# A change to a kernel

A Trainium2 kernel in Tile for eight cores. Each change is traced through the code before it is run; then its result is given, and at the end why.

## The inputs

From the reference program:

~~~python
kernel_name = 'mk_vit_tower_cls_d1_tok_img256_r4_722f26'
~~~

The reference program's inputs, by name, type and shape, before any split over the cores:

~~~text
x: bfloat16 [4, 64, 128, 64]
cls_tok: bfloat16 [1, 1, 64]
L0_tok_W: bfloat16 [64, 1152]
L0_attn_Wq: bfloat16 [64, 64]
L0_attn_bq: bfloat16 [64]
L0_attn_Wk: bfloat16 [64, 64]
L0_attn_bk: bfloat16 [64]
L0_attn_Wv: bfloat16 [64, 64]
L0_attn_bv: bfloat16 [64]
L0_attn_beta: bfloat16 [2]
L0_ffn_Wg: bfloat16 [64, 8]
L0_ffn_bg: bfloat16 [8]
L0_ffn_W1: bfloat16 [8, 64, 256]
L0_ffn_b1: bfloat16 [8, 256]
L0_ffn_W2: bfloat16 [8, 256, 64]
L0_ffn_b2: bfloat16 [8, 64]
~~~

## The kernel

This version passes the check below.

~~~python
import math
import ml_dtypes
import numpy as np
import concourse.bass as bass
import concourse.tile as tile
from concourse import mybir
BF = mybir.dt.bfloat16
F32 = mybir.dt.float32
ALU = mybir.AluOpType
ACT = mybir.ActivationFunctionType
AX = mybir.AxisListType
EPS = 1e-5
SCALES = (24.0, 720.0)
C_ID, C_AVG, C_CEN, C_I2, C_BSEL, C_END = 0, 128, 256, 320, 384, 512
LOGIT_BOUND = 60.0
def input_shard_spec():
    return {"x": (("core_a", "core_b"), None, None, None)}
def _bf(a):
    return np.ascontiguousarray(a.astype(ml_dtypes.bfloat16))
def _dft():
    c = np.zeros((36, 32))
    t = np.arange(16)
    rows = [np.cos(2 * np.pi * f * t / 16) / 4 for f in range(9)]
    rows += [-np.sin(2 * np.pi * f * t / 16) / 4 * (0 < f < 8) for f in range(9)]
    for q in range(2):
        for f in range(18):
            for jh in range(2):
                for h in range(2):
                    for j in range(4):
                        c[q * 18 + f, q * 16 + jh * 8 + j * 2 + h] = rows[f][8 * h + 4 * jh + j]
    return _bf(c)
def _consts():
    c = np.zeros((128, C_END))
    c[:, C_ID:C_ID + 128] = np.eye(128)
    c[:, C_AVG:C_AVG + 128] = np.kron(np.eye(2), np.ones((64, 64)) / 64.0)
    cen = np.eye(64) - np.ones((64, 64)) / 64.0
    c[:, C_CEN:C_CEN + 64] = np.concatenate([cen, cen], 0)
    c[:, C_I2:C_I2 + 64] = np.concatenate([np.eye(64), np.eye(64)], 0)
    for p in (65, 66):
        c[0, C_BSEL + p] = 1
    for p in (67, 68):
        c[1, C_BSEL + p] = 1
    return _bf(c)
def _trig(pos, first):
    pos = np.asarray(pos, np.float64)
    r = [np.full(pos.shape, first)]
    for T in SCALES:
        r += [np.cos(2 * np.pi * pos / T), np.sin(2 * np.pi * pos / T)]
    return np.stack(r)
def _tables():
    col = np.arange(512)
    nh, k, v = col // 256, (col // 64) % 4, col % 64
    out = []
    for half in range(2):
        own = 1 + v * 16 + half * 8 + nh * 4 + k
        oth = 1 + v * 16 + (1 - half) * 8 + nh * 4 + k
        out.append(np.concatenate([_trig(np.concatenate([own, [0], oth]), 1.0),
                                   _trig(np.concatenate([own, [0]]), 0.0)], 1))
    return _bf(np.stack(out))
def _sel():
    s = np.zeros((2, 128, 2), np.float32)
    s[0, :, 0] = 1.0
    s[1, :, 1] = 1.0
    return s
def kernel(tc: tile.TileContext, ins: dict, outs: list) -> None:
    nc = tc.nc
    out = outs[0]
    x = ins["x"]
    pe, dve, act, pool, sp = nc.tensor, nc.vector, nc.scalar, nc.gpsimd, nc.sync
    fdr = nc.inline_tensor(_dft(), name="dftc")
    cdr = nc.inline_tensor(_consts(), name="cst")
    tdr = nc.inline_tensor(_tables(), name="trig")
    sdr = nc.inline_tensor(_sel(), name="stab")
    with (
        tc.sbuf_pool(name="sb", bufs=1) as sb,
        tc.sbuf_pool(name="wk", bufs=2) as wk,
        tc.psum_pool(name="pb", bufs=2) as pb,
        tc.psum_pool(name="ps", bufs=3) as ps,
        tc.psum_pool(name="pa", bufs=1) as pa,
        tc.manual_schedule(),
    ):
        def big():
            return pb.tile([128, 1024], F32, tag="big", name="big")
        def small():
            return ps.tile([128, 512], F32, tag="small", name="small")
        def acc():
            return pa.tile([128, 512], F32, tag="acc", name="acc")
        row = lambda d: d.rearrange("(o p) -> o p", o=1)
        col = lambda d: d.rearrange("(p o) -> p o", o=1)
        act.preload_act_table_set("natural_log_exp_and_others")
        wf = sb.tile([36, 32, 64], BF, name="wf")
        dft = sb.tile([36, 32], BF, name="dft")
        cst = sb.tile([128, C_END], BF, name="cst")
        wq = sb.tile([64, 64], BF, name="wq")
        wkt = sb.tile([64, 64], BF, name="wkt")
        for q in range(2):
            act.dma_start(out=wf[q * 18:q * 18 + 18],
                          in_=ins["L0_tok_W"][q * 32:q * 32 + 32, :].rearrange("i (f c) -> f i c", c=64))
        half_s = sp.partition_id() % 2
        beta = sb.tile([2, 1], BF, name="beta")
        xt = [sb.tile([128, 8, 4, 64], BF, name=f"xt{g}") for g in range(2)]
        xh = x[0].rearrange("c (hf m jh j) v -> hf jh c m (j v)", hf=2, jh=2, j=4)
        own_src = xh[bass.ds(half_s, 1)].rearrange("a jh c m f -> (a jh) c m f")
        oth_src = xh[bass.ds(1 - half_s, 1)].rearrange("a jh c m f -> (a jh) c m f")
        def xload(g, src):
            for jh in range(2):
                sp.dma_start(out=xt[g][jh * 64:jh * 64 + 64].rearrange("p m j v -> p m (j v)"), in_=src[jh])
        w1 = sb.tile([128, 8, 256], BF, name="w1")
        w2 = sb.tile([128, 8, 2, 64], BF, name="w2")
        xn2 = sb.tile([128, 5, 128], BF, name="xn2")
        vc = sb.tile([128, 128], BF, name="vc")
        half2 = sb.tile([128, 64], BF, name="half2")
        xn2t = sb.tile([128, 640], BF, name="xn2t")
        qt = sb.tile([128, 514], BF, name="qt")
        kt = sb.tile([128, 1026], BF, name="kt")
        warm = sb.tile([128, 512], BF, name="warm")
        dve.memset(warm[:], 0.0)
        dve.memset(kt[64:128, :], 0.0)
        dve.memset(w1[64:128].rearrange("p e h -> p (e h)"), 0.0)
        dve.memset(qt[64:128, :], 0.0)
        xload(0, own_src)
        half_row = lambda t, c0, c1: t[bass.ds(half_s, 1), :, c0:c1].rearrange("a r c -> (a r) c")
        sel = sb.tile([128, 2], F32, name="sel")
        tq = sb.tile([69, 513], BF, name="tq")
        sp.dma_start(out=sel[:], in_=half_row(sdr, 0, 2))
        sp.dma_start(out=cst[:], in_=cdr[:, :])
        xload(1, oth_src)
        sp.dma_start(out=tq[64:69, :], in_=half_row(tdr, 1025, 1538))
        sp.dma_start(out=kt[64:69, 0:1025], in_=half_row(tdr, 0, 1025))
        sp.dma_start(out=w1[0:64], in_=ins["L0_ffn_W1"][:, :, :].rearrange("e d h -> d e h"))
        sp.dma_start(out=w1[64:65].rearrange("p e h -> p (e h)"),
                     in_=ins["L0_ffn_b1"][:, :].rearrange("(o e) h -> o (e h)", o=1))
        sp.dma_start(out=w2[:].rearrange("p e c d -> p e (c d)"),
                     in_=ins["L0_ffn_W2"][:, :, :].rearrange("e (p c) d -> p e (c d)", c=2))
        padt = sb.tile([64, 64], BF, name="padt")
        blk8 = sb.tile([64, 8, 64], BF, name="blk8")
        et = [sb.tile([128, 4, 64], BF, name=f"et{g}") for g in range(2)]
        etp = [sb.tile([128, 64], BF, name=f"etp{g}") for g in range(2)]
        ut = [[sb.tile([128, 257], BF, name=f"ut{g}{nh}") for nh in range(2)] for g in range(2)]
        wvv = sb.tile([64, 64], BF, name="wvv")
        bq = sb.tile([64, 1], BF, name="bq")
        wva = sb.tile([69, 65], BF, name="wva")
        clsb = sb.tile([128, 64], BF, name="clsb")
        wg = sb.tile([128, 8], BF, name="wg")
        b2 = sb.tile([128, 64], BF, name="b2")
        pool.dma_start(out=dft[:], in_=fdr[:, :])
        pool.dma_start(out=beta[:], in_=col(ins["L0_attn_beta"][:]))
        pool.dma_start(out=wq[:], in_=ins["L0_attn_Wq"][:, :])
        pool.dma_start(out=wkt[:], in_=ins["L0_attn_Wk"][:, :])
        pool.dma_start(out=padt[:], in_=x[0, :, 127, :])
        pool.dma_start(out=blk8[:].rearrange("p j v -> p (j v)"), in_=x[0, :, 64:72, :].rearrange("c j v -> c (j v)"))
        pool.dma_start(out=bq[:], in_=col(ins["L0_attn_bq"][:]))
        pool.dma_start(out=ut[0][1][0:64, 256:257], in_=col(ins["cls_tok"][0, 0]))
        pool.dma_start(out=wvv[:], in_=ins["L0_attn_Wv"][:, :])
        halfrow = sb.tile([1, 128], BF, name="halfrow")
        eps = sb.tile([128, 1], F32, name="eps")
        mhalf = sb.tile([128, 4], F32, name="mhalf")
        auw = sb.tile([64, 66], BF, name="auw")
        onec = sb.tile([64, 1], F32, name="onec")
        dve.memset(eps[:], EPS)
        dve.memset(halfrow[:], 0.5)
        dve.memset(onec[:], 1.0)
        dve.memset(mhalf[:], -0.5)
        dve.memset(auw[:], 0.0)
        dve.memset(wg[:], 0.0)
        dve.memset(b2[:], 0.0)
        dve.memset(ut[0][0][:, 256:257], 0.0)
        dve.memset(ut[0][1][64:128, 256:257], 0.0)
        dve.memset(wva[:], 0.0)
        dve.memset(wva[64:65, 64:65], 1.0)
        pool.dma_start(out=wva[64:65, 0:64], in_=row(ins["L0_attn_bv"][:]))
        pool.dma_start(out=clsb[:], in_=ins["cls_tok"][0].to_broadcast([128, 64]))
        pool.dma_start(out=wg[0:64], in_=ins["L0_ffn_Wg"][:, :])
        pool.dma_start(out=wg[64:65], in_=row(ins["L0_ffn_bg"][:]))
        pool.dma_start(out=b2[0:8, :], in_=ins["L0_ffn_b2"][:, :])
        ops = [acc()]
        def fill(n, cols=512, dst=None):
            for _ in range(n):
                pe.matmul((ops[0] if dst is None else dst)[:, 0:cols], lhsT=warm[:, 0:128], rhs=warm[:, 0:cols], start=True, stop=True,
                          skip_group_check=True)
        fill(6)
        wps = [small(), small()]
        weff = sb.tile([128, 4, 128], BF, name="weff")
        wdst = weff[:].rearrange("p j (h q i i2) -> p i2 (j h) q i", h=2, q=2, i2=2)
        for b in range(2):
            for i in range(8):
                ii = 2 * (8 * b + i)
                pe.matmul(wps[b][:, i * 32:i * 32 + 32], lhsT=wf[:, ii:ii + 2, :].rearrange("p a c -> p (a c)"),
                          rhs=dft[:], start=True, stop=True)
        fill(3)
        for b in range(2):
            wsrc = wps[b][:, 0:256].rearrange("p (i q jh t) -> p jh t q i", i=8, q=2, jh=2)
            for i2 in range(2):
                for jh in range(2):
                    d = wdst[jh * 64:jh * 64 + 64, i2, :, :, 8 * b:8 * b + 8]
                    s_ = wsrc[i2 * 64:i2 * 64 + 64, jh]
                    if b:
                        act.copy(d, s_)
                    else:
                        dve.tensor_copy(d, s_)
        sa = auw[:, 0:64]
        uq = sb.tile([128, 2], F32, name="uq")
        ausq = sb.tile([64, 66], F32, name="ausq")
        aus = sb.tile([64, 1], F32, name="aus")
        flag = sb.tile([1, 1], mybir.dt.int32, name="flag")
        dve.tensor_scalar(auw[0:2, 65:66], beta[:], math.sqrt(2.0) / 64.0, None, ALU.mult)
        def conv(g, u, part):
            for j in range(4):
                s = dict(start=(j == 0), stop=(j == 3))
                if part == 0:
                    pe.matmul(u[0][:, 0:320], lhsT=weff[:, j, :], rhs=xt[g][:, 0:5, j, :], **s)
                elif part == 1:
                    pe.matmul(u[1][:, 0:256], lhsT=weff[:, j, :], rhs=xt[g][:, 4:8, j, :], **s)
                else:
                    pe.matmul(u[1][:, 256:320], lhsT=weff[:, j, :], rhs=et[g][:, j, :], start=(j == 0), stop=False)
                    pe.matmul(u[1][:, 256:320], lhsT=weff[:, j, :], rhs=etp[g][:], start=False, stop=(j == 3))
        def tok_copy(g, u, nh, r):
            p = slice(r * 64, r * 64 + 64)
            (act.copy if nh == 0 or (g and r == 0) else dve.tensor_copy)(ut[g][nh][p, 0:256], u[nh][p, r * 64:r * 64 + 256])
        def edge(g):
            for jh in range(2):
                p = slice(jh * 64, jh * 64 + 64)
                dve.tensor_scalar(etp[g][p, :], padt[:], sel[0:64, 1 - g:2 - g], None, ALU.mult)
                dve.tensor_scalar(et[g][p].rearrange("p j v -> p (j v)"),
                                  blk8[:, jh * 4:jh * 4 + 4, :].rearrange("p j v -> p (j v)"), sel[0:64, g:g + 1], None,
                                  ALU.mult)
        W = (257, 256)
        sq = [sb.tile([128, W[g]], BF, name=f"sq{g}") for g in range(2)]
        rstd = [sb.tile([128, W[g]], F32, name=f"rstd{g}") for g in range(2)]
        K0 = (0, 513)
        def center(g, hc):
            for r in range(2):
                pe.matmul(hc[r * 64:r * 64 + 64, 0:W[g]], lhsT=cst[:, C_CEN:C_CEN + 64],
                          rhs=ut[g][r][:, 0:W[g]], start=True, stop=True)
        def square(g, hc):
            act.activation(sq[g][:], hc[:, 0:W[g]], ACT.Square)
        def average(g, var):
            pe.matmul(var[:, 0:W[g]], lhsT=cst[:, C_AVG:C_AVG + 128], rhs=sq[g][:], start=True, stop=True)
        def rms(g, var):
            act.activation(rstd[g][:], var[:, 0:W[g]], ACT.Ln, bias=eps[:])
            act.activation(rstd[g][:], rstd[g][:], ACT.Exp, scale=-0.5)
        def scale(g, hc):
            dve.tensor_tensor(kt[0:64, K0[g]:K0[g] + 256], hc[0:64, 0:256], rstd[g][0:64, 0:256], ALU.mult)
            dve.tensor_tensor(kt[0:64, K0[g] + 256:K0[g] + 256 + W[g]], hc[64:128, 0:W[g]], rstd[g][64:128, :], ALU.mult)
        edge(0)
        u0 = [big(), big()]
        for part in range(3):
            conv(0, u0, part)
        aps = small()
        pe.matmul(aps[0:64, 0:64], lhsT=wq[:], rhs=wkt[:], start=True, stop=True)
        pe.matmul(aps[0:64, 64:65], lhsT=wkt[:], rhs=bq[:], start=True, stop=True)
        for nh in range(2):
            for r in range(2):
                tok_copy(0, u0, nh, r)
        dve.tensor_scalar(sa, aps[0:64, 0:64], 0.125, None, ALU.mult)
        dve.tensor_scalar(auw[:, 64:65], aps[0:64, 64:65], 1.0 / 64.0, None, ALU.mult)
        act.activation(ausq[:], auw[:], ACT.Square, accum_out=aus[:])
        hc0 = small()
        center(0, hc0)
        pe.matmul(aps[0:1, 66:67], lhsT=aus[:], rhs=onec[:], start=True, stop=True)
        pe.matmul(aps[:, 65:66], lhsT=cst[0:2, C_BSEL:C_BSEL + 128], rhs=beta[:], start=True, stop=True)
        square(0, hc0)
        dve.tensor_scalar(flag[:], aps[0:1, 66:67], LOGIT_BOUND ** 2 / (3.0 * 64.0 ** 2), None, ALU.is_le)
        var0 = small()
        average(0, var0)
        safe = nc.values_load(flag[0:1, 0:1], engines=[mybir.EngineType.PE, mybir.EngineType.Activation,
                                                       mybir.EngineType.DVE])
        rms(0, var0)
        edge(1)
        dve.tensor_scalar(uq[0:64, 0:1], aps[0:64, 64:65], 0.125, None, ALU.mult)
        dve.tensor_copy(uq[64:69, 1:2], aps[64:69, 65:66])
        u1 = [big(), big()]
        conv(1, u1, 0)
        wvp = ps.tile([64, 64], BF, tag="small", name="wvp")
        pe.transpose(wvp[:], wvv[:], cst[0:64, C_ID:C_ID + 64])
        conv(1, u1, 1)
        conv(1, u1, 2)
        dve.tensor_copy(wva[0:64, 0:64], wvp[:])
        dve.tensor_scalar(qt[64:69, 0:513], tq[64:69, :], uq[64:69, 1:2], None, ALU.mult)
        fill(1, 256)
        tok_copy(1, u1, 0, 0)
        tok_copy(1, u1, 0, 1)
        tok_copy(1, u1, 1, 0)
        scale(0, hc0)
        tok_copy(1, u1, 1, 1)
        g0, g1 = small(), small()
        pe.matmul(g0[0:64, 0:256], lhsT=sa, rhs=kt[0:64, 0:256], start=True, stop=True)
        pe.matmul(g1[0:64, 0:257], lhsT=sa, rhs=kt[0:64, 256:513], start=True, stop=True)
        act.activation(qt[0:64, 0:256], g0[0:64, 0:256], ACT.Identity, bias=uq[0:64, 0:1])
        dve.tensor_scalar(qt[0:64, 256:513], g1[0:64, 0:257], uq[0:64, 0:1], None, ALU.add)
        hc1 = small()
        center(1, hc1)
        square(1, hc1)
        def maxima():
            var = small()
            average(1, var)
            rms(1, var)
            scale(1, hc1)
            neg = sb.tile([128, 128], BF, name="neg")
            dve.tensor_scalar(neg[:], cst[:, C_ID:C_ID + 128], -1.0, None, ALU.mult)
            mxr = sb.tile([128, 4], F32, name="mxr")
            mxb = sb.tile([128, 4], BF, name="mxb")
            lastp = small()
            for k in range(4):
                s = big()
                qs = slice(k * 128, k * 128 + 128)
                pe.matmul(s[:, 0:512], lhsT=qt[:, qs], rhs=kt[:, 0:512], start=True, stop=True)
                pe.matmul(s[:, 512:1024], lhsT=qt[:, qs], rhs=kt[:, 512:1024], start=True, stop=True)
                pe.matmul(lastp[:, k:k + 1], lhsT=qt[:, qs], rhs=kt[:, 1024:1025], start=True, stop=True)
                dve.reduce_max(mxr[:, k:k + 1], s[:], AX.X)
            dve.tensor_tensor(mxb[:], mxr[:], lastp[:, 0:4], ALU.max)
            s = big()
            pe.matmul(s[0:1, 0:512], lhsT=qt[:, 512:513], rhs=kt[:, 0:512], start=True, stop=True)
            pe.matmul(s[0:1, 512:1024], lhsT=qt[:, 512:513], rhs=kt[:, 512:1024], start=True, stop=True)
            pe.matmul(lastp[0:1, 4:5], lhsT=qt[:, 512:513], rhs=kt[:, 1024:1025], start=True, stop=True)
            cmx = sb.tile([1, 1], F32, name="cmx")
            dve.reduce_max(cmx[:], s[0:1, :], AX.X)
            dve.tensor_tensor(cmx[:], cmx[:], lastp[0:1, 4:5], ALU.max)
            mrp = small()
            for k in range(4):
                pe.matmul(mrp[64:65, k * 128:k * 128 + 128], lhsT=mxb[:, k:k + 1], rhs=neg[:], start=True, stop=True)
            dve.tensor_copy(qt[64:65, 0:512], mrp[64:65, :])
            dve.tensor_scalar(qt[64:65, 512:513], cmx[:], -1.0, None, ALU.mult)
        with tc.If(safe == 0):
            maxima()
        vsb = sb.tile([128, 8, 65], BF, name="vsb")
        kcol = [j * 128 if j < 4 else j * 128 + 1 for j in range(8)]
        def values(g):
            vps = small()
            for j in range(4):
                c0 = kcol[g * 4 + j]
                pe.matmul(vps[:, j * 65:j * 65 + 65], lhsT=kt[0:69, c0:c0 + 128], rhs=wva[:], start=True, stop=True)
            dve.tensor_copy(vsb[:, g * 4:g * 4 + 4].rearrange("p j d -> p (j d)"), vps[:, 0:260])
        qv = qt[:, 0:512].rearrange("p (nh k v) -> p k nh v", nh=2, k=4)
        def scores(hf, g, parts=1):
            s = big()
            p = wk.tile([128, 4, 256], BF, name=f"p{hf}{g}", bufs=1)
            for j in range(4):
                c0 = kcol[g * 4 + j]
                pe.matmul(s[:, j * 256:j * 256 + 256], lhsT=kt[:, c0:c0 + 128], rhs=qv[:, 2 * hf:2 * hf + 2],
                          start=True, stop=True)
                if (j + 1) % (4 // parts) == 0:
                    a = j + 1 - 4 // parts
                    act.activation(p[:, a:j + 1].rearrange("p a b -> p (a b)"), s[:, a * 256:j * 256 + 256], ACT.Exp)
            return p
        def pv(hf, g, p):
            for kk in range(2):
                for j in range(4):
                    pe.matmul(ops[hf][:, kk * 65:kk * 65 + 65], lhsT=p[:, j, kk * 128:kk * 128 + 128],
                              rhs=vsb[:, g * 4 + j, :], start=(g == 0 and j == 0 and kk == 0), stop=(g == 1 and j == 3),
                              skip_group_check=True)
        ktcb = sb.tile([69, 128], BF, name="ktcb")
        wtb = sb.tile([128, 5, 128], BF, name="wtb")
        pool.memset(xn2[:], 0.0)
        pool.memset(xn2[:, :, 64:65], 1.0)
        pool.memset(wtb[:], 0.0)
        pq = sb.tile([128, 9], BF, name="pq")
        pool.memset(pq[:], 0.0)
        pool.memset(vc[:], 0.0)
        pool.tensor_copy(ktcb[:], kt[0:69, 512:513].to_broadcast([69, 128]))
        half = sb.tile([128, 128], BF, name="half")
        pool.tensor_scalar(half[:], cst[:, C_ID:C_ID + 128], 0.5, None, ALU.mult)
        h2 = sb.tile([128, 5, 64], F32, name="h2")
        mine = sb.tile([128, 5, 64], BF, name="mine")
        wts = sb.tile([128, 5, 8], F32, name="wts")
        mv = [sb.tile([128, 3, 2], F32, name=f"mv{hf}") for hf in range(2)]
        vcb = sb.tile([128, 65], BF, name="vcb")
        pc = sb.tile([128, 4], F32, name="pc")
        dg = [sb.tile([128, 128], BF, name=f"dg{k}") for k in range(4)]
        hres = sb.tile([128, 4, 64], F32, name="hres")
        def cls_key():
            cps = small()
            for k in range(4):
                for nh in range(2):
                    c0 = nh * 256 + k * 64
                    pe.matmul(cps[nh * 64:nh * 64 + 64, 65 + k:66 + k], lhsT=qt[:, c0:c0 + 64], rhs=kt[:, 512:513],
                              start=True, stop=True)
            pe.matmul(cps[:, 0:65], lhsT=ktcb[:], rhs=wva[:], start=True, stop=True)
            act.activation(pc[:], cps[:, 65:69], ACT.Exp)
            return cps
        def cls_diag(cps):
            dve.tensor_copy(vcb[:], cps[:, 0:65])
            for k in range(2):
                dve.tensor_scalar(dg[k][:], cst[:, C_ID:C_ID + 128], pc[:, k:k + 1], None, ALU.mult)
            for k in range(2, 4):
                pool.tensor_scalar(dg[k][:], cst[:, C_ID:C_ID + 128], pc[:, k:k + 1], None, ALU.mult)
        def pv_cls(hf):
            for kk in range(2):
                pe.matmul(ops[hf][:, kk * 65:kk * 65 + 65], lhsT=dg[2 * hf + kk][:], rhs=vcb[:], start=False, stop=False,
                          skip_group_check=True)
        def residual():
            hrp = small()
            for k in range(4):
                for nh in range(2):
                    pe.matmul(hrp[nh * 64:nh * 64 + 64, k * 64:k * 64 + 64], lhsT=ut[0][nh][:, k * 64:k * 64 + 64],
                              rhs=cst[:, C_I2:C_I2 + 64], start=True, stop=True)
            dve.tensor_copy(hres[:].rearrange("p k d -> p (k d)"), hrp[:, 0:256])
        pt = {}
        var1 = small()
        average(1, var1)
        rms(1, var1)
        cps = cls_key()
        pt[0, 0] = scores(0, 0)
        pt[1, 0] = scores(1, 0)
        scale(1, hc1)
        values(0)
        cls_diag(cps)
        pool.tensor_scalar(half2[:], cst[:, C_I2:C_I2 + 64], 0.5, None, ALU.mult)
        pool.memset(mine[:, 0, :], 0.0)
        residual()
        pt[0, 1] = scores(0, 1)
        values(1)
        pv(0, 0, pt[0, 0])
        pv_cls(0)
        pt[1, 1] = scores(1, 1)
        ops.append(small())
        pv(1, 0, pt[1, 0])
        pv(0, 1, pt[0, 1])
        cq = small()
        for j in range(8):
            pe.matmul(cq[:, j:j + 1], lhsT=kt[0:69, kcol[j]:kcol[j] + 128], rhs=qt[0:69, 512:513], start=True, stop=True)
        pe.matmul(cq[:, 8:9], lhsT=ktcb[:], rhs=qt[0:69, 512:513], start=True, stop=True)
        act.activation(pq[:, 0:8], cq[:, 0:8], ACT.Exp)
        act.activation(pq[0:1, 8:9], cq[0:1, 8:9], ACT.Exp)
        pv_cls(1)
        st = [sb.tile([128, 3, 6], F32, name=f"st{hf}") for hf in range(2)]
        def ln2(hf, between=None):
            ov = ops[hf][:, 0:130].rearrange("p (k d) -> p k d", k=2)
            rinv = sb.tile([128, 3], F32, name=f"rinv{hf}")
            dve.reciprocal(rinv[:, 0:2], ov[:, :, 64])
            if hf:
                dve.reciprocal(rinv[:, 2:3], cq[:, 128:129])
            for i in range(2):
                dve.scalar_tensor_tensor(h2[:, 2 * hf + i, :], ov[:, i, 0:64], rinv[:, i:i + 1], hres[:, 2 * hf + i, :],
                                         ALU.mult, ALU.add)
                if i == 0 and between:
                    between()
            if hf:
                dve.scalar_tensor_tensor(h2[:, 4, :], cq[:, 64:128], rinv[:, 2:3], clsb[:], ALU.mult, ALU.add)
        def ln2_stats(hf):
            for i in range(2 + hf):
                dve.bn_stats(st[hf][:, i, :], h2[:, 2 * hf + i, :])
            for i in range(2 + hf):
                dve.bn_aggr(mv[hf][:, i, :], st[hf][:, i, :])
        def ln2_rstd(hf):
            n = 2 + hf
            rs = sb.tile([128, 3], F32, name=f"rs{hf}")
            if hf == 0:
                act.activation(rs[:, 0:n], mv[hf][:, 0:n, 1], ACT.Ln, bias=eps[:])
                act.activation(rs[:, 0:n], rs[:, 0:n], ACT.Exp, scale=-0.5)
            else:
                dve.tensor_scalar(rs[:, 0:n], mv[hf][:, 0:n, 1], EPS, None, ALU.add)
                pool.tensor_tensor(rs[:, 0:n], rs[:, 0:n], mhalf[:, 0:n], ALU.pow)
            return rs
        def ln2_apply(hf, rs):
            m = mv[hf]
            for i in range(2 + hf):
                dve.tensor_scalar(xn2[:, 2 * hf + i, 0:64], h2[:, 2 * hf + i, :], m[:, i, 0:1], rs[:, i:i + 1],
                                  ALU.subtract, ALU.mult)
        def ln2_turn(hf):
            tp = ps.tile([128, 512], BF, tag="small", name="tp")
            for i in range(3 if hf else 2):
                pe.transpose(tp[:, i * 128:i * 128 + 128], xn2[:, 2 * hf + i, :], cst[:, C_ID:C_ID + 128])
            w = 384 if hf else 256
            def out_copy():
                dve.tensor_copy(xn2t[:, hf * 256:hf * 256 + w], tp[:, 0:w])
            return out_copy
        def gate(hf):
            n = 3 if hf else 2
            lg = small()
            for i in range(n):
                c0 = (2 * hf + i) * 128
                pe.matmul(lg[:, i * 8:i * 8 + 8], lhsT=xn2t[:, c0:c0 + 128], rhs=wg[:], start=True, stop=True)
            lgv = lg[:, 0:n * 8].rearrange("p (n e) -> p n e", e=8)
            m8 = sb.tile([128, 3, 8], F32, name=f"m8{hf}")
            for i in range(n):
                dve.max(m8[:, i, :], lg[:, i * 8:i * 8 + 8])
            sm = sb.tile([128, 3], F32, name=f"sm{hf}")
            dve.tensor_tensor(sm[:, 0:n], m8[:, 0:n, 0], m8[:, 0:n, 1], ALU.add)
            dd = sb.tile([128, 3, 8], F32, name=f"dd{hf}")
            dve.scalar_tensor_tensor(dd[:, 0:n], sm[:, 0:n].unsqueeze(2).to_broadcast([128, n, 8]), -0.5, lgv,
                                     ALU.mult, ALU.add)
            mk = sb.tile([128, 3, 8], F32, name=f"mk{hf}")
            dve.tensor_tensor(mk[:, 0:n], lgv, m8[:, 0:n, 1:2].to_broadcast([128, n, 8]), ALU.is_ge)
            return dd, mk, n
        def gate_tanh(hf, dd, mk, n):
            th = sb.tile([128, 3, 8], F32, name=f"th{hf}")
            act.activation(th[:, 0:n], dd[:, 0:n], ACT.Tanh)
            return th, mk, n
        def gate_wts(hf, th, mk, n):
            dve.scalar_tensor_tensor(wts[:, 2 * hf:2 * hf + n], th[:, 0:n], 1.0, mk[:, 0:n], ALU.add, ALU.mult)
            dve.tensor_copy(wtb[:, 2 * hf:2 * hf + n, 0:8], wts[:, 2 * hf:2 * hf + n])
        def gate_weights(hf):
            wp = small()
            wt = sb.tile([128, 257], BF, name=f"wt{hf}")
            for i in range(2):
                pe.matmul(wp[:, 1 + i * 128:i * 128 + 129], lhsT=wtb[:, 2 * hf + i, :], rhs=half[:], start=True, stop=True)
            if hf:
                pe.matmul(wp[:, 0:1], lhsT=wtb[:, 4, :], rhs=half[:, 0:1], start=True, stop=True)
            dve.tensor_copy(wt[:, 1 - hf:257], wp[:, 1 - hf:257])
            return wt
        class Experts:
            def __init__(self, hf):
                self.hf, self.cols = hf, slice(hf * 256, hf * 256 + 256)
                self.z = sb.tile([128, 2, 8, 64], BF, name=f"z{hf}")
                self.s = sb.tile([128, 4, 2, 64], BF, name=f"s{hf}")
                self.hb = {}
                self.f = None if hf else acc()
                self.last = 2 if hf else 3
            def fill(self, n):
                for _ in range(n):
                    pe.matmul(self.f[:, 128:512], lhsT=warm[:, 0:128], rhs=warm[:, 0:384], start=True, stop=True,
                              skip_group_check=True)
            def up(self, ep, hp=None):
                hp = big() if hp is None else hp
                for i in range(4):
                    e, c = ep * 2 + i // 2, i % 2
                    pe.matmul(hp[:, i * 256:i * 256 + 256], lhsT=w1[:, e, c::2], rhs=xn2t[:, self.cols],
                              start=True, stop=True)
                hb = wk.tile([128, 4, 256], BF, name="hb", bufs=5)
                act.activation(hb[:].rearrange("p a b -> p (a b)"), hp[:], ACT.Gelu)
                self.hb[ep] = hb
            def down(self, ep):
                hf, hb = self.hf, self.hb[ep]
                y = small()
                yv = y[:, 0:256].rearrange("p (k e d) -> p k e d", k=2, e=2)
                for i in range(4):
                    e, c = ep * 2 + i // 2, i % 2
                    for kk in range(2):
                        pe.matmul(yv[:, kk, i // 2, :], lhsT=hb[:, i, kk * 128:kk * 128 + 128], rhs=w2[:, e, c, :],
                                  start=(i == 0 and kk == 0), stop=(c == 1), skip_group_check=True)
                es = slice(ep * 2, ep * 2 + 2)
                def weigh(pair=True):
                    dve.tensor_tensor(self.z[:, :, es, :], yv,
                                      wts[:, 2 * hf:2 * hf + 2, es].unsqueeze(3).to_broadcast([128, 2, 2, 64]), ALU.mult)
                    if pair:
                        pool.tensor_tensor(self.s[:, ep], self.z[:, :, ep * 2, :], self.z[:, :, ep * 2 + 1, :], ALU.add)
                return weigh
            def fv(self):
                return self.f[:, 0:128].rearrange("p (k d) -> p k d", k=2)
            def add(self, ep, pair=True):
                self.f = acc() if self.f is None else self.f
                for a in [self.s[:, ep]] if pair else [self.z[:, :, ep * 2, :], self.z[:, :, ep * 2 + 1, :]]:
                    pe.matmul(self.fv(), lhsT=half[:], rhs=a, start=(ep == 0), stop=(ep == self.last),
                              skip_group_check=True)
                if ep == 3:
                    hf = self.hf
                    dve.tensor_tensor(mine[:, 2 * hf + 1:2 * hf + 3, :], self.fv(), h2[:, 2 * hf:2 * hf + 2, :], ALU.add)
            def last_up(self):
                hp = big()
                for i in range(4):
                    pe.matmul(hp[:, i * 256:i * 256 + 256], lhsT=w1[:, 6 + i // 2, i % 2::2], rhs=xn2t[:, self.cols],
                              start=True, stop=True)
                self.wh = sb.tile([128, 2, 8], F32, name="wh")
                pool.tensor_scalar(self.wh[:], wts[:, 2 * self.hf:2 * self.hf + 2, :], 0.5, None, ALU.mult)
                self.hl = []
                for i in range(2):
                    hb = wk.tile([128, 2, 256], BF, name=f"hl{i}", bufs=1)
                    act.activation(hb[:].rearrange("p a b -> p (a b)"), hp[:, i * 512:i * 512 + 512], ACT.Gelu)
                    self.hl.append(hb)
            def residual(self):
                hf = self.hf
                self.r = sb.tile([128, 2, 64], F32, name=f"r{hf}")
                dve.tensor_tensor(self.r[:], self.fv(), h2[:, 2 * hf:2 * hf + 2, :], ALU.add)
            def last_down(self):
                hf = self.hf
                for i in range(2):
                    y = small()
                    for c in range(2):
                        for kk in range(2):
                            pe.matmul(y[:, kk * 64:kk * 64 + 64], lhsT=self.hl[i][:, c, kk * 128:kk * 128 + 128],
                                      rhs=w2[:, 6 + i, c, :], start=(c == 0 and kk == 0), stop=(c == 1),
                                      skip_group_check=True)
                    dst = mine[:, 2 * hf + 1:2 * hf + 3, :] if i else self.r
                    for kk in range(2):
                        dve.scalar_tensor_tensor(dst[:, kk, :], y[:, kk * 64:kk * 64 + 64], self.wh[:, kk, 6 + i:7 + i],
                                                 self.r[:, kk, :], ALU.mult, ALU.add)
            def bias(self, wt):
                for kk in range(2):
                    pe.matmul(self.f[:, kk * 64:kk * 64 + 64], lhsT=wt[:, 1 + kk * 128:kk * 128 + 129], rhs=b2[:],
                              start=False, stop=False, skip_group_check=True)
        def cls_up():
            hp = small()
            for i in range(16):
                pe.matmul(hp[:, i:i + 1], lhsT=w1[:, i // 2, i % 2::2], rhs=xn2t[:, 512:513], start=True, stop=True)
            hcb = sb.tile([128, 16], BF, name="hcb")
            return hcb, lambda: act.activation(hcb[:], hp[:, 0:16], ACT.Gelu)
        def cls_down(hcb):
            hw = sb.tile([128, 8, 2], BF, name="hw")
            dve.tensor_tensor(hw[:], hcb[:].rearrange("p (e c) -> p e c", c=2),
                              wts[:, 4, :].unsqueeze(2).to_broadcast([128, 8, 2]), ALU.mult)
            fc = small()
            for e in range(8):
                pe.matmul(fc[:, 0:2], lhsT=w2[:, e].rearrange("p c d -> p (c d)"), rhs=hw[:, e, :], start=(e == 0),
                          stop=(e == 7))
            for c in range(2):
                dve.tensor_copy(vc[c * 64:c * 64 + 64, 0:1], fc[c * 64:c * 64 + 64, c:c + 1])
        def cls_out(wt):
            fr = small()
            pe.matmul(fr[:, 0:64], lhsT=wt[:, 0:128], rhs=b2[:], start=True, stop=False)
            pe.matmul(fr[:, 0:64], lhsT=vc[:], rhs=half2[:], start=False, stop=True)
            dve.tensor_tensor(mine[0:1, 0, :], fr[0:1, 0:64], h2[0:1, 4, :], ALU.add)
        ln2(0)
        ln2_stats(0)
        rs0 = ln2_rstd(0)
        pv(1, 1, pt[1, 1])
        for j in range(8):
            pe.matmul(cq[:, 64:129], lhsT=pq[:, j:j + 1].to_broadcast([128, 128]), rhs=vsb[:, j, :], start=(j == 0), stop=False)
        pe.matmul(cq[:, 64:129], lhsT=pq[:, 8:9].to_broadcast([128, 128]), rhs=vcb[:], start=False, stop=True)
        x0 = Experts(0)
        hp0 = big()
        fill(4, dst=hp0)
        ln2_apply(0, rs0)
        turn0 = ln2_turn(0)
        ln2(1, turn0)
        ln2_stats(1)
        rs1 = ln2_rstd(1)
        x0.up(0, hp0)
        gt0 = gate(0)
        x0.up(1)
        ln2_apply(1, rs1)
        gate_wts(0, *gate_tanh(0, *gt0))
        x0.fill(2)
        x0.up(2)
        z0 = x0.down(0)
        ln2_turn(1)()
        z0()
        x0.up(3)
        gt1 = gate(1)
        th1 = gate_tanh(1, *gt1)
        x1 = Experts(1)
        x1.up(0)
        x0.down(1)()
        gate_wts(1, *th1)
        gw0 = gate_weights(0)
        x1.up(1)
        x0.down(2)()
        gw1 = gate_weights(1)
        x1.up(2)
        x0.down(3)()
        hcb, cls_gelu = cls_up()
        cls_gelu()
        x1.last_up()
        x1.down(0)()
        for ep in range(3):
            x0.add(ep)
        x0.bias(gw0)
        x0.add(3)
        x1.down(1)()
        cls_down(hcb)
        x1.down(2)(False)
        x1.add(0)
        x1.bias(gw1)
        cls_out(gw1)
        x1.add(1)
        every = sb.tile([128, 8, 5, 64], BF, name="every")
        with tc.collective(replica_groups=[list(range(8))], shared_outs=[every[:]], sems=2) as cc:
            def send(sem, k0, k1):
                cc.remote_dma_broadcast_einops(every[:, :, k0:k1, :].rearrange("p r k d -> p r (k d)"),
                                               mine[:, k0:k1, :].rearrange("p k d -> p (k d)"),
                                               remote_sem=sem, repeat="R p f -> S p R f")
            send(cc.sems[0], 0, 3)
            x1.add(2, False)
            x1.residual()
            x1.last_down()
            send(cc.sems[1], 3, 5)
            for sem in cc.sems:
                cc.wait_inc(sem, 16, acquire=[every[:]])
        ov = out[:, 1:1025, :].rearrange("b (v hf nh k) d -> hf nh v b (k d)", hf=2, nh=2, k=4)
        ev = every[:, :, 1:5, :].rearrange("p (b hf) k d -> p hf b (k d)", hf=2)
        for nh in range(2):
            for hf, eng in enumerate((pool, act if nh else sp)):
                eng.dma_start(out=ov[hf, nh], in_=ev[nh * 64:nh * 64 + 64, hf])
        sp.dma_start(out=out[:, 0, :].rearrange("(o b) d -> o b d", o=1), in_=every[0:1, 0:8:2, 0, :])
~~~

## The check

Each version is built for the chip and then run in the instruction-level simulator with its race detector on. The run must end, and the outputs must be finite and agree with the reference within bounds. A version can fail by a data race, a semaphore race, a deadlock, NaN or inf, wrong values, a read of memory that it has not written, or a refusal by the build. The simulator fills memory that was never written with NaN and refuses most reads of bytes that still belong to an earlier tile. Tile gives a tile its slot at its first write; tiles of one tag take their slots in the order in which the code first writes them, while other ready work may be reordered; a deadlock over slots is found when the kernel is built.

## Change 1, to the kernel above

~~~diff
--- before.py
+++ after.py
@@ -331,13 +331,13 @@
                 c0 = kcol[g * 4 + j]
                 pe.matmul(vps[:, j * 65:j * 65 + 65], lhsT=kt[0:69, c0:c0 + 128], rhs=wva[:], start=True, stop=True)
             dve.tensor_copy(vsb[:, g * 4:g * 4 + 4].rearrange("p j d -> p (j d)"), vps[:, 0:260])
-        qv = qt[:, 0:512].rearrange("p (nh k v) -> p k nh v", nh=2, k=4)
+        qv = qt[:, 0:512].rearrange("p (nh k2 kk v) -> p nh kk k2 v", nh=2, k2=2, kk=2)
         def scores(hf, g, parts=1):
             s = big()
             p = wk.tile([128, 4, 256], BF, name=f"p{hf}{g}", bufs=1)
             for j in range(4):
                 c0 = kcol[g * 4 + j]
-                pe.matmul(s[:, j * 256:j * 256 + 256], lhsT=kt[:, c0:c0 + 128], rhs=qv[:, 2 * hf:2 * hf + 2],
+                pe.matmul(s[:, j * 256:j * 256 + 256], lhsT=kt[:, c0:c0 + 128], rhs=qv[:, hf],
                           start=True, stop=True)
                 if (j + 1) % (4 // parts) == 0:
                     a = j + 1 - 4 // parts
@@ -361,7 +361,8 @@
         half = sb.tile([128, 128], BF, name="half")
         pool.tensor_scalar(half[:], cst[:, C_ID:C_ID + 128], 0.5, None, ALU.mult)
         h2 = sb.tile([128, 5, 64], F32, name="h2")
-        mine = sb.tile([128, 5, 64], BF, name="mine")
+        mine = [sb.tile([128, 2, 64], BF, name=f"mine{hf}") for hf in range(2)]
+        mcls = sb.tile([1, 64], BF, name="mcls")
         wts = sb.tile([128, 5, 8], F32, name="wts")
         mv = [sb.tile([128, 3, 2], F32, name=f"mv{hf}") for hf in range(2)]
         vcb = sb.tile([128, 65], BF, name="vcb")
@@ -371,9 +372,9 @@
         def cls_key():
             cps = small()
             for k in range(4):
-                for nh in range(2):
-                    c0 = nh * 256 + k * 64
-                    pe.matmul(cps[nh * 64:nh * 64 + 64, 65 + k:66 + k], lhsT=qt[:, c0:c0 + 64], rhs=kt[:, 512:513],
+                for k2 in range(2):
+                    c0 = k // 2 * 256 + (2 * k2 + k % 2) * 64
+                    pe.matmul(cps[k2 * 64:k2 * 64 + 64, 65 + k:66 + k], lhsT=qt[:, c0:c0 + 64], rhs=kt[:, 512:513],
                               start=True, stop=True)
             pe.matmul(cps[:, 0:65], lhsT=ktcb[:], rhs=wva[:], start=True, stop=True)
             act.activation(pc[:], cps[:, 65:69], ACT.Exp)
@@ -391,8 +392,9 @@
         def residual():
             hrp = small()
             for k in range(4):
-                for nh in range(2):
-                    pe.matmul(hrp[nh * 64:nh * 64 + 64, k * 64:k * 64 + 64], lhsT=ut[0][nh][:, k * 64:k * 64 + 64],
+                for k2 in range(2):
+                    c0 = (2 * k2 + k % 2) * 64
+                    pe.matmul(hrp[k2 * 64:k2 * 64 + 64, k * 64:k * 64 + 64], lhsT=ut[0][k // 2][:, c0:c0 + 64],
                               rhs=cst[:, C_I2:C_I2 + 64], start=True, stop=True)
             dve.tensor_copy(hres[:].rearrange("p k d -> p (k d)"), hrp[:, 0:256])
         pt = {}
@@ -406,7 +408,6 @@
         values(0)
         cls_diag(cps)
         pool.tensor_scalar(half2[:], cst[:, C_I2:C_I2 + 64], 0.5, None, ALU.mult)
-        pool.memset(mine[:, 0, :], 0.0)
         residual()
         pt[0, 1] = scores(0, 1)
         values(1)
@@ -545,7 +546,7 @@
                               skip_group_check=True)
                 if ep == 3:
                     hf = self.hf
-                    dve.tensor_tensor(mine[:, 2 * hf + 1:2 * hf + 3, :], self.fv(), h2[:, 2 * hf:2 * hf + 2, :], ALU.add)
+                    dve.tensor_tensor(mine[hf][:], self.fv(), h2[:, 2 * hf:2 * hf + 2, :], ALU.add)
             def last_up(self):
                 hp = big()
                 for i in range(4):
@@ -571,7 +572,7 @@
                             pe.matmul(y[:, kk * 64:kk * 64 + 64], lhsT=self.hl[i][:, c, kk * 128:kk * 128 + 128],
                                       rhs=w2[:, 6 + i, c, :], start=(c == 0 and kk == 0), stop=(c == 1),
                                       skip_group_check=True)
-                    dst = mine[:, 2 * hf + 1:2 * hf + 3, :] if i else self.r
+                    dst = mine[hf] if i else self.r
                     for kk in range(2):
                         dve.scalar_tensor_tensor(dst[:, kk, :], y[:, kk * 64:kk * 64 + 64], self.wh[:, kk, 6 + i:7 + i],
                                                  self.r[:, kk, :], ALU.mult, ALU.add)
@@ -599,7 +600,7 @@
             fr = small()
             pe.matmul(fr[:, 0:64], lhsT=wt[:, 0:128], rhs=b2[:], start=True, stop=False)
             pe.matmul(fr[:, 0:64], lhsT=vc[:], rhs=half2[:], start=False, stop=True)
-            dve.tensor_tensor(mine[0:1, 0, :], fr[0:1, 0:64], h2[0:1, 4, :], ALU.add)
+            dve.tensor_tensor(mcls[:], fr[0:1, 0:64], h2[0:1, 4, :], ALU.add)
         ln2(0)
         ln2_stats(0)
         rs0 = ln2_rstd(0)
@@ -636,39 +637,44 @@
         x1.up(1)
         x0.down(2)()
         gw1 = gate_weights(1)
-        x1.up(2)
-        x0.down(3)()
-        hcb, cls_gelu = cls_up()
-        cls_gelu()
-        x1.last_up()
-        x1.down(0)()
-        for ep in range(3):
-            x0.add(ep)
-        x0.bias(gw0)
-        x0.add(3)
-        x1.down(1)()
-        cls_down(hcb)
-        x1.down(2)(False)
-        x1.add(0)
-        x1.bias(gw1)
-        cls_out(gw1)
-        x1.add(1)
-        every = sb.tile([128, 8, 5, 64], BF, name="every")
-        with tc.collective(replica_groups=[list(range(8))], shared_outs=[every[:]], sems=2) as cc:
-            def send(sem, k0, k1):
-                cc.remote_dma_broadcast_einops(every[:, :, k0:k1, :].rearrange("p r k d -> p r (k d)"),
-                                               mine[:, k0:k1, :].rearrange("p k d -> p (k d)"),
-                                               remote_sem=sem, repeat="R p f -> S p R f")
-            send(cc.sems[0], 0, 3)
+        every = [sb.tile([64, 8, 4, 64], BF, name=f"every{hf}") for hf in range(2)]
+        ecls = sb.tile([1, 8, 64], BF, name="ecls")
+        with tc.collective(replica_groups=[list(range(8))], shared_outs=[every[0][:], ecls[:], every[1][:]], sems=3) as cc:
+            def send(hf):
+                cc.remote_dma_broadcast_einops(every[hf][:].rearrange("p r k d -> p r (k d)"),
+                                               mine[hf][:].rearrange("(k p) a d -> k p (a d)", k=2),
+                                               remote_sem=cc.sems[hf], repeat="R k p f -> S p R (k f)")
+            x1.up(2)
+            x0.down(3)()
+            hcb, cls_gelu = cls_up()
+            cls_gelu()
+            x1.last_up()
+            for ep in range(3):
+                x0.add(ep)
+            x0.bias(gw0)
+            x1.down(0)()
+            x0.add(3)
+            send(0)
+            x1.down(1)()
+            cls_down(hcb)
+            x1.down(2)(False)
+            x1.add(0)
+            x1.bias(gw1)
+            cls_out(gw1)
+            cc.remote_dma_broadcast_einops(ecls[:], mcls[:], remote_sem=cc.sems[2], repeat="R p f -> S p R f")
+            x1.add(1)
             x1.add(2, False)
             x1.residual()
             x1.last_down()
-            send(cc.sems[1], 3, 5)
-            for sem in cc.sems:
-                cc.wait_inc(sem, 16, acquire=[every[:]])
+            send(1)
+            cc.wait_inc(cc.sems[0], 16, acquire=[every[0][:]])
+            cc.wait_inc(cc.sems[2], 16, acquire=[ecls[:]])
+            cc.wait_inc(cc.sems[1], 16, acquire=[every[1][:]])
         ov = out[:, 1:1025, :].rearrange("b (v hf nh k) d -> hf nh v b (k d)", hf=2, nh=2, k=4)
-        ev = every[:, :, 1:5, :].rearrange("p (b hf) k d -> p hf b (k d)", hf=2)
-        for nh in range(2):
-            for hf, eng in enumerate((pool, act if nh else sp)):
-                eng.dma_start(out=ov[hf, nh], in_=ev[nh * 64:nh * 64 + 64, hf])
-        sp.dma_start(out=out[:, 0, :].rearrange("(o b) d -> o b d", o=1), in_=every[0:1, 0:8:2, 0, :])
+        def store(nh, engines):
+            ev = every[nh][:].rearrange("p (b hf) k d -> p hf b (k d)", hf=2)
+            for hf in range(2):
+                engines[hf].dma_start(out=ov[hf, nh], in_=ev[:, hf])
+        store(0, (sp, sp))
+        sp.dma_start(out=out[:, 0, :].rearrange("(o b) d -> o b d", o=1), in_=ecls[:, 0:8:2, :])
+        store(1, (sp, act))
~~~

### Trace

1. Hunks in order.
- `qv` is re-split to "p nh kk k2 v"; `scores` takes `qv[:, hf]`.
- `mine` becomes two [128,2,64] tiles plus `mcls` [1,64].
- `cls_key` and `residual` use new column offsets.
- The memset of `mine[:, 0, :]` goes.
- `add`, `last_down` and `cls_out` write the new tiles.
- The tail opens the collective earlier, with three shared outputs and three semaphores. It also moves `x0.add` ahead of `x1.down(0)`, sends three times and stores from `every[0]`, `ecls`, `every[1]`.

2. Query order. Columns of `qt` are nh*256 + k*64 + v with k = 2*k2 + kk. `qv[:, hf]` leaves [p, kk, k2, v] with strides 64, 128, 1. Score column kk*128 + k2*64 + v of half hf therefore holds query nh=hf, k=2*k2+kk. For hf=0, kk=1, k2=1, v=0 the source column is 192, so k=3. The operand has 2*2*64 = 256 columns, the same count and number of dimensions as `qv[:, 2*hf:2*hf+2]` had. The 256 fp32 outputs are 1 KiB, and two j share each 2 KiB bank without crossing it.

3. Do the CLS key and the residual follow the same order? `c0 = k // 2 * 256 + (2 * k2 + k % 2) * 64` for k=3, k2=1 gives 256+192 = 448: nh=1, k=3. That lands on partitions 64..127 of column 68, read as `pc[:, 3]` and used as `dg[2*1+1]`. For k=0, k2=1, c0=128, which is query k=2 of nh=0 and matches step 2 at kk=0, k2=1. `residual` reads `ut[0][k // 2]` at (2*k2+k%2)*64, at most 192..255, inside 257 columns. Both agree with `scores`. `h2`, `wts` and `xn2` are all indexed 2*hf+kk, so they carry the order unchanged.

4. Does the maxima branch depend on the old order? It reads `qt` column by column and writes row 64 at the same columns, so it does not see `qv`.

5. New tiles' writers. `mine[0]` gets its full [128,2,64] in `x0.add(3)`, shape (2,64) against `self.fv()` and `h2[:, 0:2, :]`. `mine[1]` is written in `last_down` at i=1 for kk=0 and 1, so it is whole before `send(1)`. `x1.add` never runs ep=3. `mcls[:]` is written in `cls_out` from `fr[0:1, 0:64]`, partition 0, with one PSUM input and one SBUF input on VectorE, which is legal. The removed memset served rows 1..127 of old slot 0; nothing sends those rows now.

6. The moved adds: can a slot cycle arise? `x0.add(0..2)` needs `self.s` of x0, written by Pool after `x0.down(0..2)`, all earlier in the code. `x0.add(3)` needs `x0.down(3)()`, also earlier. `acc` has one slot. `x1.add(0)` first writes the next acc tile and must await the DVE read of `x0.f`, issued in `x0.add(3)` before it. Closed.

7. Small ring of three: y of x0.down(3), `hp` of `cls_up`, y of x1.down(0), y of x1.down(1), `fc`, y of x1.down(2), `fr`, two ys of `last_down`. Every tile's reader is issued before the tile three places later is written, in the same sequence as before. The bias still follows `x0.add(0)`, whose start=True clears the bank's bits, so it adds onto columns already written.

8. Does `send(0)` in the middle stall an engine in a cycle? It needs `mine[0]`, hence DVE, PE and Pool work all earlier in code. Later Pool work, the pair add of `x1.down(1)`, is not among its inputs. Peers open the collective before their own `x1.up(2)`, so a handshake at the opening does not rest on a later send. No cycle shows.

9. Layout of the send. Source `mine[hf]` becomes [k2=2, v=64, 128]; the target is `every[hf]` as [64, 8, 256] under "R k p f -> S p R (k f)". Element (k2, v, kk*64+d) goes to v, rank, k2*128+kk*64+d = (2*k2+kk)*64+d, so k is natural. Both sides hold 2*64*128 = 16384 elements per rank.

10. The source pattern has two partition-stepping dimensions. The Trainium skill warns that an SBUF-side DMA pattern whose non-leading dimension steps partitions mis-addresses on the chip, and advises separate DMAs. Whether `remote_dma_broadcast_einops` peels k off into separate transfers, or hands on one pattern, is not printed. If it peels, does the count change? The old send met 16 from eight ranks, two per rank; a split that doubled this would reach 32 and let the wait of 16 pass early. The lowering decides both points, so this stays an open risk rather than a finding. The `mcls` send has one partition of 128 bytes and rests on the same unseen lowering.

11. Waits: sems 0, 2 and 1 are each awaited once for 16, each acquiring its own tile: `every[0]`, `ecls`, `every[1]`. Each has one send per rank, so the three streams do not share a semaphore.

12. Stores. `ev[:, hf]` is [64, 4, 256] and `ov[hf, nh]` is [64 v, 4 b, 256]; rank = b*2+hf as before. Token 1 + v*16 + hf*8 + nh*4 + k matches step 9. `ecls[:, 0:8:2, :]` is [1,4,64], one rank per batch entry. All stores are on sp and act, both allowed to issue DMAs, and the dtype handling is unchanged. Per-partition growth is about 4 KiB for `every`; the printed tiles are far from the limit.

13. Weighing: the permutation is consistent from query through output, no slot cycle appears, and every new tile is written before it is read. The riskiest new access is the `(k p)` source of `send`; its element map closes with "R k p f -> S p R (k f)", while its lowering is unseen. The forecast is a pass, with a mis-lowered send or an extra semaphore count as the main doubt.

Verdict before the run: it passes the check (chance of passing: 66 in 100).

### Result

The version was refused by the build.

~~~text
AssertionError: an SBUF operand that walks partition rows in a dim other than its first is built with AP.rearrange_multi_partition, not passed as a plain AP: AP(tensor=Tile(name='mine0_395', shape=VecI64([128, 2, 64]), dtype=dt.bfloat16, base_partition=0, manual_sbuf_range=None, manual_base_name=None, donated_from=None), offset=0, ap=[[8192, 2], [128, 64], [1, 128]], const_val=None, runtime_checks=(), dep_tracking_offset=None)
~~~

## Trying a fix

The build refuses the plain source pattern of send: `mine[hf][:].rearrange("(k p) a d -> k p (a d)", k=2)`, a line of the change. In the message, [8192, 2] is k, a jump of 64 rows of 128 elements; [128, 64] is p, one row per step; [1, 128] is (a d). So dim 1 walks partition rows too, the open risk of step 10. A repair has to move the same elements with only the first dim stepping partitions, or use the named builder. Slicing partitions k*64 to k*64+63 does so with the call form of the earlier kernel; target columns 2*k and 2*k+1 keep the map. Each broadcast brings 8*2 = 16, so sems 0 and 1 must each be awaited for 32. The ecls send has one partition and needs no mending.

~~~diff
--- before.py
+++ after.py
@@ -642,7 +642,8 @@
         with tc.collective(replica_groups=[list(range(8))], shared_outs=[every[0][:], ecls[:], every[1][:]], sems=3) as cc:
             def send(hf):
-                cc.remote_dma_broadcast_einops(every[hf][:].rearrange("p r k d -> p r (k d)"),
-                                               mine[hf][:].rearrange("(k p) a d -> k p (a d)", k=2),
-                                               remote_sem=cc.sems[hf], repeat="R k p f -> S p R (k f)")
+                for k in range(2):
+                    cc.remote_dma_broadcast_einops(every[hf][:, :, 2 * k:2 * k + 2, :].rearrange("p r k d -> p r (k d)"),
+                                                   mine[hf][k * 64:k * 64 + 64].rearrange("p a d -> p (a d)"),
+                                                   remote_sem=cc.sems[hf], repeat="R p f -> S p R f")
             x1.up(2)
             x0.down(3)()
@@ -668,7 +669,7 @@
             x1.last_down()
             send(1)
-            cc.wait_inc(cc.sems[0], 16, acquire=[every[0][:]])
+            cc.wait_inc(cc.sems[0], 32, acquire=[every[0][:]])
             cc.wait_inc(cc.sems[2], 16, acquire=[ecls[:]])
-            cc.wait_inc(cc.sems[1], 16, acquire=[every[1][:]])
+            cc.wait_inc(cc.sems[1], 32, acquire=[every[1][:]])
         ov = out[:, 1:1025, :].rearrange("b (v hf nh k) d -> hf nh v b (k d)", hf=2, nh=2, k=4)
         def store(nh, engines):
~~~

Each source is now [64, 128] and steps partitions only in its first dim, so the assertion no longer applies. The two pushes of a half fill disjoint columns of `every[hf]`, and 32 counts both from all eight cores. The new risks are the source half on partitions 64 to 127 going to 0 to 63, and two sends on one semaphore. The one-partition send and the early opening are still unproven by a run. A pass is the more likely outcome. Chance of passing: 76 in 100.

The patched version passed the check.

The patched version passed the check, so the sliced sources, the crossing from partitions 64 to 127 to 0 to 63, and the two waits for 32 hold together there; it was not run on a chip. The patch cures the fault for the check and adds no order. It gives up the single broadcast per half: four broadcasts now carry `mine`, two on each of its semaphores. The early opening and the `ecls` send stay.

## Why change 1 failed

The deciding rule is the message's own: an SBUF operand that walks partition rows in a dim other than its first may not be passed as a plain AP. The Trainium skill's DMA page gives the geometry behind it, that the partition is taken from dim 0 only. It says that such patterns build, whereas this builder refuses the operand. The earlier kernel was protected by `"p k d -> p (k d)"`, which kept all partitions in the first dim.

On a chip. The build refuses this version, so no program exists and nothing reaches a chip.

The trace in hindsight. Step 10 stopped short. It saw the two partition-stepping dimensions, then called the point "an open risk rather than a finding" because the lowering was unseen. The [step, count] list could be written out from printed lines, and it made the operand suspect as a plain AP; that the build refuses it is known only from the message.

Step 13 carried this into a forecast of a pass. Its remark that the element map "closes with" the `repeat` string is true, but that string only pairs elements and does not make the source operand legal.

The doubt in step 10 over the count has a settled answer: one pushing broadcast adds 2 per sender, 16 in all. The patched version waits for 32 because it issues two broadcasts on each of those two semaphores. The `mcls` send goes through the same call, as step 10 says, but its partition dim stays first, so this fault does not touch it; that send passed unchanged. Step 1 is loose on one point: `x0.add(0)` to `x0.add(2)` move ahead of `x1.down(0)()`, while `x0.add(3)` still follows it. Nothing in the failure turns on this. The arithmetic of steps 2, 3, 9 and 12 holds on recount.

To carry over. When a change splits the partition dim of an SBUF tile in the operand of a remote broadcast, write out the [step, count] list; if any dim after the first steps whole rows, a plain `rearrange` is refused here. Send one partition slice per broadcast and add up the counts, or build the operand with the `rearrange_multi_partition` that the message names.
